# A change to a kernel

A Trainium2 kernel in raw Bass for eight cores. Each change is traced through the code before it is run; then its result is given, and at the end why.

## The inputs

From the reference program:

~~~python
kernel_name = 'mk_macaron_d1_jaxref_r8_2299a0'
~~~

The reference program's inputs, by name, type and shape, before any split over the cores:

~~~text
L0_attn_x: float32 [4, 1024, 128]
L0_attn_Wq: float32 [128, 128]
L0_attn_bq: float32 [128]
L0_attn_Wk: float32 [128, 128]
L0_attn_bk: float32 [128]
L0_attn_Wv: float32 [128, 128]
L0_attn_bv: float32 [128]
L0_attn_Wo: float32 [128, 128]
L0_attn_bo: float32 [128]
L0_ffn_Wg: float32 [128, 8]
L0_ffn_bg: float32 [8]
L0_ffn_W1: float32 [8, 128, 512]
L0_ffn_b1: float32 [8, 512]
L0_ffn_W2: float32 [8, 512, 128]
L0_ffn_b2: float32 [8, 128]
~~~

## The kernel

This version passes the check below. Parts that the changes do not touch are left out, as marked.

~~~python
from contextlib import ExitStack
import numpy as np
import concourse.bass as bass
import concourse.mybir as mybir
F32 = mybir.dt.float32
F32R = mybir.dt.float32r
U32 = mybir.dt.uint32
ALU = mybir.AluOpType
ACT = mybir.ActivationFunctionType
AX = mybir.AxisListType
P = 128
D = 128
B, S = 4, 1024
CORES = 8
CORES_PER_SEQ = CORES // B
OWN = S // CORES_PER_SEQ
# ... lines 17 to 20 left out
HC = F // P
CH = 512
CT = CH // P
# ... lines 24 to 31 left out
BUSY = {("turn_xn",): 3, ("max", 0, 3): 2, ("max", 0, 4): 3, ("max", 0, 5): 3, ("place", 0): 4}
# ... lines 33 to 35 left out
UNIT = 2
LAG = 2
H, DH = 16, 8
HG = 4
G = H // HG
SLOT = P // HG
ROWS = SLOT // DH
PARTS = ROWS - 1
SUM_ROW = 1
KT = S // P
QT = OWN // P
HALF = 512
PAIR = 2
RING = 7
QUERY, KEY, QUERY_SWAPPED, KEY_SWAPPED, VALUE = range(5)
MATS = 5
ATT_LOADS = 6 + G
# ... lines 53 to 57 left out
def wait(eng, sem, n):
    if n > 0:
        eng.wait_ge(sem, n)
def three_pass(pe, out, lhs, rhs, start, stop, passes=range(3)):
    pairs = ((0, 0), (1, 0), (0, 1))
    for n in passes:
        a, b = pairs[n]
        ins = pe.matmul(out, lhs[a], rhs[b], start=start and n == 0, stop=stop and n == len(pairs) - 1)
    return ins
# ... lines 67 to 69 left out
    def sb(self, name, shape, dt=F32):
        return self.ctx.enter_context(self.nc.sbuf_tensor(f"{self.tag}_{name}", shape, dt))
    def psum(self, name, shape):
        return self.ctx.enter_context(self.nc.psum_tensor(f"{self.tag}_{name}", shape, F32))
    def sem(self, name):
        return self.ctx.enter_context(self.nc.semaphore(f"{self.tag}_{name}"))
class Kept:
    def __init__(self, nc, ctx):
        k = Scope(nc, ctx, "kept")
        self.x_all = k.sb("x_all", [P, TILES * D])
# ... lines 80 to 94 left out
        self.raw = [self.region[:, 0:OWN], self.region[:, OWN:OWN + S]]
        self.xn_others = self.region[:, 3 * F:4 * F]
        self.att_w_raw = self.region[:, (W_RING // 2) * 2 * F:][:, 0:MATS * D].rearrange("p (m d) -> p m d", m=MATS)
        self.att_w = [k.sb(f"att_w_{p}", [P, MATS, D], F32R) for p in ("hi", "lo")]
        self.wo = k.sb("wo", [P, G, D])
        self.b_qk = k.sb("b_qk", [P, MATS])
        self.b_v = k.sb("b_v", [P, 1])
        self.wo_flat = k.sb("wo_flat", [P, D])
        self.b_o = k.sb("b_o", [P, D])
        self.rope = k.sb("rope", [P, 2, S])
        self.xn = k.sb("xn", [P, QT, D])
        self.att_stats = k.sb("att_stats", [P, QT, 6])
        self.att_mean_var = k.sb("att_mean_var", [P, QT, 2])
        self.att_var_eps = k.sb("att_var_eps", [P, QT])
        self.att_rstd = k.sb("att_rstd", [P, QT])
        self.high = [k.sb("high_q", [P, OWN], F32R), k.sb("high_k", [P, S], F32R)]
        self.low = [k.sb("low_q", [P, OWN], F32R), k.sb("low_k", [P, S], F32R)]
        self.first_query = k.sb("first_query", [P, OWN], F32R)
        self.spread = k.sb("spread", [P, ROWS + HG * (P + SLOT)], F32R)
        self.max_rows = k.sb("max_rows", [P, HG])
        self.neg_max_part = k.sb("neg_max_part", [P, 2, QT, HG])
# ... lines 116 to 131 left out
def part(h):
    return slice(h * OWN, (h + 1) * OWN)
def att_statistics(dve, kept, h):
    base = 2 * QT * h
    for t in range(QT):
        at = slice(h * OWN + t * P, h * OWN + (t + 1) * P)
        dve.bn_stats(kept.att_stats[:, t, :], kept.x_all[:, at]).then_inc(kept.ln_step, 1)
    dve.wait_ge(kept.ln_step, base + QT)
    for t in range(QT):
        dve.bn_aggr(kept.att_mean_var[:, t, :], kept.att_stats[:, t, :]).then_inc(kept.ln_step, 1)
    dve.wait_ge(kept.ln_step, base + 2 * QT)
# ... lines 143 to 146 left out
def att_normalise(dve, kept, h):
    dve.wait_ge(kept.rstd_ready, h + 1)
    for t in range(QT):
        at = slice(h * OWN + t * P, h * OWN + (t + 1) * P)
# ... lines 151 to 156 left out
def rotate(dve, kept, m, h, made, swapped, filled, read):
    a, b = kept.xn[:, :, :].rearrange("p t d -> p (t d)"), kept.raw[m][:, part(h)]
    high = kept.high[m][:, part(h)]
    for table, (out, bank, w) in enumerate(((a, made, m), (b, swapped, m + 2))):
        dve.wait_ge(*filled[table])
        dve.scalar_tensor_tensor(out, bank, kept.b_qk[:, w:w + 1], kept.rope[:, table, part(h)],
                                 ALU.add, ALU.mult).then_inc(read[table][0], 1)
    for sem, n in read:
# ... lines 165 to 175 left out
def fill_spread(pool, kept):
    pool.memset(kept.spread[:, :].bitcast(F32), 0.0).then_inc(kept.spread_filled, 1)
    pool.wait_ge(kept.spread_filled, 1)
    out = kept.spread[:, ROWS:].rearrange("p (j c) -> p j c", j=HG)[:, :, 0:SLOT:ROWS]
    pool.tensor_copy(out, kept.ident[:, 0:HG * DH].rearrange("p (j d) -> p j d", j=HG)).then_inc(kept.spread_filled, 1)
def spread(kept, j, r):
    return kept.spread[:, j * P + ROWS - r:(j + 1) * P + ROWS - r]
def place_queries(sp, kept, out, g, done):
    rows = slice(g * P // ROWS, (g + 1) * P // ROWS)
    for r, p in enumerate((kept.high, kept.high, kept.low)):
        sp.dma_start(out[r::ROWS, :].bitcast(F32), p[QUERY][rows, :].bitcast(F32)).then_inc(done, 16)
def place_keys(sp, kept, out, g, j, h, done, low_waited=None):
    rows = slice((g * HG + j) * DH, (g * HG + j + 1) * DH)
    for r, p in ((0, kept.high), (2, kept.high), (1, kept.low)):
        if p is kept.low and low_waited is not None:
            sp.wait_ge(*low_waited)
        sp.dma_start(out[j * SLOT + r:(j + 1) * SLOT:ROWS, j, :].bitcast(F32),
                     p[KEY][rows, part(h)].bitcast(F32)).then_inc(done, 16)
def ffn_phase(nc, tag, kept, n_tokens, ffn, first, c_dram, out_dram):
# ... lines 195 to 198 left out
    with ExitStack() as ctx:
        ph = Scope(nc, ctx, tag)
# ... lines 201 to 283 left out
        UNITS = HC // UNIT
# ... lines 285 to 296 left out
        def _(sp):
# ... lines 298 to 306 left out
            if first:
                sp.dma_start(x_all[:, 0:CH].rearrange("p (t d) -> p t d", d=D),
# ... lines 309 to 312 left out
                for e in range(E):
# ... lines 314 to 316 left out
                    sp.dma_start(w_raw[:, e % W_RING, F:2 * F].rearrange("p (c d) -> p c d", d=D),
# ... lines 318 to 321 left out
                    if e == 2:
                        sp.dma_start(x_all[:, CH:].rearrange("p (t d) -> p t d", d=D),
# ... lines 324 to 331 left out
                sp.dma_start(kept.wo_flat[:, :], ffn["Wo"]).then_inc(kept.att_loaded, 16)
                sp.dma_start(kept.b_o[:, :], ffn["b_o"].partition_broadcast(P)).then_inc(kept.att_loaded, 16)
                for g in range(G):
                    sp.dma_start(kept.wo[0::ROWS, g, :], ffn["Wo"][g * P // G:(g + 1) * P // G, :]).then_inc(kept.att_loaded, 16)
# ... lines 336 to 348 left out
            else:
# ... lines 350 to 353 left out
                sp.dma_start(out_dram.rearrange("(t p) d -> p t d", p=P),
                             x_all[:, tokens(0)].rearrange("p (t d) -> p t d", d=D)).then_inc(stored, 16)
                sp.wait_ge(stored, 16)
        @block.gpsimd
        def _(pool):
            if first:
                pool.memset(kept.wo[:, :, :], 0.0).then_inc(filled, 1)
# ... lines 361 to 381 left out
        def _(dve):
            steps = [0]
            def step(ins):
                ins.then_inc(dve_step, 1)
# ... lines 386 to 450 left out
            def hidden_low(i, n):
                dve.wait_ge(hi_ready, UNITS * i + (n + 1))
# ... lines 453 to 484 left out
            def body(k, first_chunk, last):
                for e in range(E):
# ... lines 487 to 505 left out
                    for n in range(UNITS):
# ... lines 507 to 515 left out
                    if first and last and e == 3:
                        att_normalise(dve, kept, 0)
                        dve.wait_ge(bias_filled, 1)
                        dve.tensor_tensor(kept.b_o[:, :], kept.b_o[:, :], g_bank[:, 0:D], ALU.add).then_inc(bias_added, 1)
# ... lines 520 to 531 left out
                    if first and first_chunk and e + SPLIT_AHEAD == E:
                        dve.tensor_copy(kept.own_keys, slot_rows(kept, OWN)).then_inc(kept.first_filled, 1)
                        last_rows = ident.rearrange("p (j d r) -> p j d r", j=HG, r=ROWS)[:, :, :, ROWS - 1]
# ... lines 535 to 559 left out
        def _(act):
# ... lines 561 to 571 left out
            def gelu(k, e, n):
                i = k * E + e
                if i >= H_RING:
                    act.wait_ge(lo_ready, UNITS * (i - H_RING) + n + 1)
# ... lines 576 to 597 left out
            def body(k, first_chunk, last):
                for e in range(E):
# ... lines 600 to 602 left out
                    for n in range(UNITS):
# ... lines 604 to 606 left out
                        if first and last and (e, n) == (4, UNITS - 1):
# ... lines 608 to 613 left out
                        if not last and (e, n) == (E - 1, UNITS - 1):
                            gate_out(k + 1, t_use("gate", k))
            bodies(body)
            for n in range(UNITS):
                hidden_high(LAST, n)
        @block.tensor
        def _(pe):
            def turn(n, ins_of):
                wait(pe, t_drained, n)
                for t in range(CT):
                    ins = ins_of(t)
                ins.then_inc(t_filled, 1)
# ... lines 626 to 634 left out
            def logits(k, n):
                pe.wait_ge(t_drained, n + 1)
                for t in range(CT):
                    ins = pe.matmul(g_ps[:, t, :], xn_whole[:, t * P:(t + 1) * P], kept.wg[:, :], start=False, stop=t == CT - 1)
                ins.then_inc(g_filled, 1)
# ... lines 640 to 660 left out
            def second_product(i):
                e = i % E
                wait(pe, y_scaled, i - 1)
                for c in range(HC):
                    if c % UNIT == 0:
                        pe.wait_ge(lo_ready, UNITS * i + c // UNIT + 1)
                    at = slice(F + c * P, F + (c + 1) * P)
                    ins = three_pass(pe, y_ps[:, i % 2, :], [w_hi[:, e, at], w_lo[:, e, at]],
                                     [h_hi[:, i % 2, c, :], h_lo[:, i % 2, c, :]], c == 0, c == HC - 1)
                ins.then_inc(w2_done, 1)
            if first:
                pe.wait_ge(filled, FILLED)
                keep_busy(pe, h_ps[:, 0, :], kept.wo[:, 0, :], kept.wo[:, :, :].rearrange("p t c -> p (t c)"), BUSY_FFN[0])
# ... lines 674 to 678 left out
            turn_xn(0, t_use("xn", -1))
            if first:
                pe.wait_ge(w_high_act, 1)
            keep_busy(pe, h_ps[:, 0, :], kept.w_hi[:, 0, 0:P], kept.w_hi[:, 0, 0:CH], BUSY_LOGITS)
            logits(0, t_use("xn", -1))
            keep_busy(pe, h_ps[:, 0, :], kept.w_hi[:, 0, 0:P], kept.w_hi[:, 0, 0:CH], 0 if first else BUSY_HIDDEN)
            if first:
                pe.wait_ge(b_ready, 1)
            pe.wait_ge(xhi_ready, 1)
            def body(k, first_chunk, last):
                for e in range(E):
                    i = k * E + e
                    if first and first_chunk:
                        pe.wait_ge(w_split, e + 1)
                    if not first_chunk and e == 0:
                        pe.wait_ge(xlo_ready, k + 1)
                    first_product(k, e)
                    if first_chunk and e == GATE_AT:
                        turn_gate(0, t_use("gate", -1))
                    if not last and e == E - 1:
                        turn_gate(k + 1, t_use("gate", k))
                    if not first_chunk and e == LAG:
                        turn_result(k - 1)
                    if first and last and e == 4:
                        pe.wait_ge(kept.xn_ready, QT)
                        turn(t_use("att_xn", NCH), lambda t: pe.transpose(t_ps[:, t * P:(t + 1) * P], kept.xn[:, t, :], ident))
                    if first and last and e == 2:
                        pe.wait_ge(kept.att_loaded, 16 * ATT_LOADS)
                        pe.wait_ge(logit_read, NCH)
                        pe.matmul(g_bank[:, 0:D], kept.b_v[:, :].to_broadcast([P, P]), kept.wo_flat[:, :], start=True,
                                  stop=True).then_inc(bias_filled, 1)
                    if first and last and e in (5, 6):
                        m, what = ((KEY, "att_key"), (QUERY, "att_query"))[e - 5]
                        pe.wait_ge(kept.att_w_split, 2)
                        pe.wait_ge(bias_added, 1)
                        pe.wait_ge(t_drained, t_use(what, NCH))
                        wait(pe, logit_read, NCH)
                        wait(pe, swapped_read, e - 5)
                        project(pe, kept, t_ps[:, :], m, 0).then_inc(t_filled, 1)
                        project(pe, kept, g_bank[:, :], m + 2, 0).then_inc(swapped_filled, 1)
                    if i >= LAG:
                        second_product(i - LAG)
                    if not last and e == 1:
                        turn_xn(k + 1, t_use("xn", k))
                    if not last and e == 3:
                        logit_bias(k + 1)
                        logits(k + 1, t_use("xn", k))
            def own_maximum(n):
                if n == 0:
                    pe.wait_ge(kept.query_placed[0], 16 * PARTS)
                    pe.wait_ge(gelu_done, HC * NCH * E)
                    pe.wait_ge(kept.own_placed[0], 16 * PARTS)
                for q in (2 * n, 2 * n + 1):
                    ins = pe.matmul(h_ps[:, q, :], kept.first_query[:, q * P:(q + 1) * P], kept.own_keys[:, 0, :],
                                    start=True, stop=True)
                ins.then_inc(own_max_filled, 1)
            bodies(body)
            second_product(LAST - 1)
            if first:
                for n in range(OWN_FIRST):
                    own_maximum(n)
            second_product(LAST)
            turn_result(NCH - 1)
def attention_phase(nc, tag, kept):
    x_all, ident = kept.x_all, kept.ident
    with ExitStack() as ctx:
        ph = Scope(nc, ctx, tag)
        BLOCKS = OWN // SLOT
        DEN_STEPS = 4
        SLOTS = (RING + 1) // 2
        query = [kept.first_query, ph.sb("query", [P, OWN], F32R)]
        query_max = ph.sb("query_max", [P, 2, OWN], F32R)
        key_more = ph.sb("key", [P, 4, HG, OWN], F32R)
        keys = [(kept.own_keys, key_more[:, 0]), (key_more[:, 1], key_more[:, 2]), (kept.xn_keys, key_more[:, 3])]
        value = ph.sb("value", [P, KT, H, SLOT])
        neg_max_part = kept.neg_max_part
        neg_max = ph.sb("neg_max", [P, QT, HG])
        max_cols = ph.sb("max_cols", [P, QT, P])
        prob = kept.region[:, :].rearrange("p (k j s) -> p k j s", k=2, j=HG)
        head_sum = ph.sb("head_sum", [P, 2, OWN])
# ... lines 759 to 764 stand in the diff
        query_filled = ph.sem("query_filled")
        exp_loaded = ph.sem("exp_loaded")
        filled = ph.sem("filled")
        key_filled = [ph.sem(f"key_filled{n}") for n in range(len(keys))]
        key_zeroed = ph.sem("key_zeroed")
        value_filled = ph.sem("value_filled")
        values_filled = ph.sem("values_filled")
        pro_filled = ph.sem("pro_filled")
        pro_drained = [ph.sem(f"pro_drained{n}") for n in range(SLOTS)]
        own_placed, query_placed = kept.own_placed, kept.query_placed
        a_filled = ph.sem("a_filled")
        a_drained = ph.sem("a_drained")
        bo_added = ph.sem("bo_added")
        key_placed = [ph.sem(f"key_placed{j}") for j in range(HG)]
        max_joined = ph.sem("max_joined")
        max_ready = ph.sem("max_ready")
        s_filled = ph.sem("s_filled")
        exp_done = ph.sem("exp_done")
        o_done = ph.sem("o_done")
        sum_ready = ph.sem("sum_ready")
        den_step = ph.sem("den_step")
# ... lines 786 to 791 stand in the diff
        EXPS = PAIR * POS
        def unit(u):
            j, rest = divmod(u, 2 * QT)
            return j, rest // 2, rest % 2
        PAIRS_OF_MAX = HG * QT // 2
        start = [("max", 0, 1), ("turn_xn",), ("max", 0, 2), ("max", 0, 3), ("project",), ("max", 0, 4), ("max", 0, 5)]
        start += [("place", 0), ("max", 0, 6), ("place", 1), ("max", 0, 7)]
        start += [("max", 1, n) for n in range(PAIRS_OF_MAX)] + [("turn_max",)]
        readers = {"project": 2, "place": 2, "values": 2}
        start_slot = {u: (1, 3, 0)[n % 3] for n, u in enumerate(start)}
        start_slot[("values",)] = 2
        def start_banks(u):
            return all_ps[:, 2 * start_slot[u]:2 * start_slot[u] + 2, :]
        def start_drained(u):
            return pro_drained[start_slot[u]]
        def start_count(u):
            if u == ("values",):
                return readers["values"]
            return sum(readers.get(v[0], 1) for v in start[:start.index(u) + 1] if start_slot[v] == start_slot[u])
        def start_place(u):
            return start.index(u) + 1
        def placed(t):
            return 16 * PARTS * (0, 1, 3, 5)[t]
        S_RING = RING // 2
# ... lines 816 to 824 stand in the diff
            for p in range(POS):
                at_once = 3 - p % 2 if g == 0 and p < 12 else 2
                if g == G - 2 and not coming:
# ... lines 828 to 835 stand in the diff
        early = a_order[:EARLY]
        later_uses = [[[use for use in uses if use not in early] for uses in group] for group in a_uses]
        def place(t, u):
            return a_order.index((t, u))
        def a_bank(n):
            return ring_ps[:, n % A_RING, :]
        def s_bank(n):
            return ring_ps[:, A_RING + n % S_RING, :]
        WIDE = RING // PAIR
# ... lines 845 to 859 stand in the diff
            sp.wait_ge(query_filled, 1)
            place_queries(sp, kept, query[1], 1, query_placed[1])
            sp.wait_ge(kept.low_ready[KEY], 2)
            sp.wait_ge(key_filled[1], 2)
            both = key_more[:, 1:3]
            for j in range(HG):
                rows = slice((HG + j) * DH, (HG + j + 1) * DH)
# ... lines 867 to 872 stand in the diff
                    if t < G:
                        if t < len(keys):
                            sp.wait_ge(key_filled[t], 2 * HG)
                        else:
                            sp.wait_ge(s_filled, EXPS * (t - len(keys) + 1))
                        sp.wait_ge(key_placed[j], placed(t - 1))
                        for h in range(2):
                            place_keys(sp, kept, keys[t % len(keys)][h], t, j, h, key_placed[j])
# ... lines 881 to 886 stand in the diff
            att_root(pool, kept, 1)
            pool.wait_ge(kept.xn_ready, 2 * QT)
            for h in range(2):
                at = slice(h * QT, (h + 1) * QT)
                pool.memset(value[:, at, :, :], 0.0).then_inc(value_filled, 1)
                pool.wait_ge(value_filled, 2 * h + 1)
                pool.memset(value[:, at, :, SUM_ROW:SUM_ROW + 1], 1.0).then_inc(value_filled, 1)
            pool.memset(max_cols[:, :, :], 0.0).then_inc(filled, 1)
            def fill(out):
                pool.memset(out.bitcast(F32), 0.0).then_inc(key_zeroed, 1)
            pool.wait_ge(kept.low_ready[KEY], 2)
            fill(keys[2][1])
            pool.wait_ge(values_filled, 1)
            fill(keys[2][0])
            pool.wait_ge(key_zeroed, 2)
            for j in range(HG):
                for n in range(2):
                    pool.memset(keys[2][n][j * SLOT:(j + 1) * SLOT, j, :].bitcast(F32), 1.0).then_inc(key_filled[2], 1)
            pool.wait_ge(key_filled[2], 2 * HG)
            x = x_all[:, part(0)].rearrange("p (t d) -> p t d", d=D)
            pool.tensor_tensor(x, x, kept.b_o[:, :].unsqueeze(1).to_broadcast([P, QT, D]), ALU.add).then_inc(bo_added, 1)
            for s in range(G - 1):
                pool.wait_ge(den_step, DEN_STEPS * (s + 1))
                pool.tensor_tensor(head_sum[:, s % 2, :], head_sum[:, s % 2, :], den_back[:, :], ALU.mult).then_inc(head_scaled, 1)
        @block.vector
        def _(dve):
            def start_maximum(h, n):
                u = ("max", h, n)
                j, q = divmod(2 * n, QT)
                dve.wait_ge(pro_filled, start_place(u))
                dve.tensor_reduce(neg_max_part[:, h, q:q + 2, j], start_banks(u), AX.X, ALU.max,
                                  negate=True).then_inc(start_drained(u), 1)
            def maximum(t, u):
                n = place(t, u)
                if u == 0:
                    dve.wait_ge(max_ready, t)
                dve.wait_ge(a_filled, n + 1)
                j, q, h = unit(u)
                dve.tensor_reduce(neg_max_part[:, h, q, j:j + 1], a_bank(n), AX.X, ALU.max,
                                  negate=True).then_inc(a_drained, 1)
            cols = max_cols[:, :, :].rearrange("p q (j c) -> p q j c", c=SLOT)
            def max_columns(t):
                for out in (neg_max[:, :, :], cols[:, :, :, ROWS - 1].bitcast(F32R)):
                    dve.tensor_tensor(out, neg_max_part[:, 0], neg_max_part[:, 1], ALU.min).then_inc(max_joined, 1)
                dve.wait_ge(max_joined, 2 * (t + 1))
                dve.tensor_tensor(cols[:, :, :, 2 * ROWS - 1], neg_max[:, :, :], cols[:, :, :, ROWS - 1],
                                  ALU.subtract).then_inc(max_ready, 1)
            def queries_with_max(t, bank, drained):
                dve.tensor_tensor(query_max[:, t % 2, :], query[t % 2][:, :].bitcast(F32), bank, ALU.add).then_inc(drained, 1)
            def den(s, n):
                dve.wait_ge(den_step, DEN_STEPS * s + n)
                blocks = block_sum[:, :, :]
                if n == 0:
                    if s < G - 1:
                        dve.wait_ge(sum_ready, s + 1)
                    else:
                        dve.wait_ge(o_done, KT * G)
                    ins = dve.transpose(blocks.rearrange("p b c -> p (b c)"), head_sum[:, s % 2, :] if s < G - 1 else o_ps[:, :])
                elif n == 1:
                    ins = dve.reciprocal(den_r[:, :], block_sum[:, :, SUM_ROW])
                elif n == 2:
                    ins = dve.tensor_copy(blocks, den_r[:, :].unsqueeze(2).to_broadcast([P, BLOCKS, SLOT]))
                elif n == 3:
                    wait(dve, head_scaled, s)
                    ins = dve.transpose(den_back[:, :], blocks.rearrange("p b c -> p (b c)"))
                ins.then_inc(den_step, 1)
            att_statistics(dve, kept, 1)
            start_maximum(0, 1)
            att_normalise(dve, kept, 1)
            start_maximum(0, 2)
            start_maximum(0, 3)
            start_maximum(0, 4)
            u = ("project",)
            rotate(dve, kept, KEY, 1, start_banks(u)[:, 0, :], start_banks(u)[:, 1, :],
                   [(pro_filled, start_place(u))] * 2, [(start_drained(u), start_count(u) - 1), (start_drained(u), start_count(u))])
            for n in range(5, PAIRS_OF_MAX):
                start_maximum(0, n)
            for n in range(PAIRS_OF_MAX):
                start_maximum(1, n)
            for n in range(PAIRS_OF_MAX - 3, PAIRS_OF_MAX):
                dve.wait_ge(start_drained(("max", 1, n)), start_count(("max", 1, n)))
            dve.wait_ge(filled, 1)
            max_columns(0)
            for t, u in early[:EARLY_READ]:
                maximum(t, u)
            turn = ("turn_max",)
            dve.wait_ge(pro_filled, start_place(turn))
            queries_with_max(0, start_banks(turn)[:, 0, :], start_drained(turn))
            for t, u in early[EARLY_READ:]:
                maximum(t, u)
            def add_output(bank, done):
                dve.wait_ge(bo_added, 1)
                dve.tensor_tensor(x_all[:, part(0)], x_all[:, part(0)], bank, ALU.add).then_inc(done, 1)
            for g in range(G):
                for p in range(POS):
                    for t, u in later_uses[g][p]:
# ... lines 983 to 1006 stand in the diff
            dve.wait_ge(out_added, 1)
            for q, at in enumerate(tiles):
                dve.wait_ge(out_done, q + 2)
                dve.tensor_tensor(x_all[:, at], x_all[:, at], out_tile(s, q), ALU.add).then_inc(out_added, 1)
        @block.scalar
        def _(act):
            act.activation(den_r[0:1, 0:1], kept.ones_row[0:1, 0:1], ACT.Exp).then_inc(exp_loaded, 1)
            u = ("turn_xn",)
            act.wait_ge(pro_filled, start_place(u))
            act.activation(kept.xn_others, start_banks(u)[:, 0, :], ACT.Copy).then_inc(start_drained(u), 1)
            for h in range(2):
                act.activation(keys[1][h], slot_rows(kept, OWN), ACT.Copy).then_inc(key_filled[1], 1)
            def take_keys(j):
                u = ("place", j // 2)
                act.wait_ge(pro_filled, start_place(u))
                act.wait_ge(kept.max_rows_filled, 1)
                act.activation(keys[0][1][:, j, :], start_banks(u)[:, j % 2, :], ACT.Identity,
                               bias=kept.max_rows[:, j:j + 1]).then_inc(start_drained(u), 1)
            def take_values(h):
                u = ("values",)
                act.wait_ge(values_filled, h + 1)
                act.wait_ge(value_filled, 2 * (h + 1))
                act.activation(value[:, h * QT:(h + 1) * QT, :, 0::ROWS],
                               start_banks(u)[:, h, :].rearrange("p (t h d) -> p t h d", t=QT, h=H), ACT.Copy).then_inc(start_drained(u), 1)
            take_values(0)
            for j in range(HG):
                take_keys(j)
            take_values(1)
# ... lines 1035 to 1041 stand in the diff
                    k, pair = divmod(p, PAIRS)
                    wait(act, o_done, g * KT + (k - 1))
                    if g < G - 1:
                        for n in range(PAIR):
                            act.wait_ge(s_filled, g * EXPS + (PAIR * p + n + 1))
                            act.activation(prob[:, k % 2, pair * PAIR + n, :], s_bank(g * EXPS + PAIR * p + n), ACT.Exp,
                                           scale=SCALE).then_inc(exp_done, 1)
                    else:
                        heads = slice(pair * PAIR, (pair + 1) * PAIR)
                        act.wait_ge(s_filled, g * EXPS + (PAIR * p + PAIR))
                        act.activation(prob[:, k % 2, heads, :], wide_bank(p), ACT.Exp,
                                       scale=SCALE).then_inc(exp_done, PAIR)
                    if p == SUMS_AT and g > 0:
                        take_sums(g - 1)
        @block.tensor
        def _(pe):
            def busy(out, n):
                keep_busy(pe, out, kept.w_hi[:, 0, 0:P], kept.w_hi[:, 0, 0:OWN], n)
            def make(u):
                first, second = start_banks(u)[:, 0, :], start_banks(u)[:, 1, :]
                wait(pe, start_drained(u), start_count(u) - readers.get(u[0], 1))
                busy(first, BUSY.get(u, 0))
                if u[0] == "turn_xn":
                    pe.wait_ge(kept.xn_ready, 2 * QT)
                    for t in range(QT):
                        ins = pe.transpose(first[:, t * P:(t + 1) * P], kept.xn[:, t, :], ident)
                elif u[0] == "project":
                    pe.wait_ge(start_drained(("turn_xn",)), start_count(("turn_xn",)))
                    project(pe, kept, first, KEY, 1)
                    ins = project(pe, kept, second, KEY_SWAPPED, 1)
                elif u[0] == "place":
                    heads = (2 * u[1], 2 * u[1] + 1)
                    pe.wait_ge(kept.spread_filled, 2)
                    pe.wait_ge(kept.high_ready[KEY], 2)
                    for j in heads:
                        for r in (0, 2):
                            pe.matmul((first, second)[j % 2], spread(kept, j, r), kept.high[KEY][:, part(1)], start=r == 0, stop=False)
                    pe.wait_ge(kept.low_ready[KEY], 2)
                    for j in heads:
                        ins = pe.matmul((first, second)[j % 2], spread(kept, j, 1), kept.low[KEY][:, part(1)], start=False, stop=True)
                elif u[0] == "max":
                    j, q = divmod(2 * u[2], QT)
                    if q == 0:
                        if u[1] == 0:
                            pe.wait_ge(own_placed[j], 16 * PARTS)
                        else:
                            placing = ("place", j // 2)
                            pe.wait_ge(start_drained(placing), start_count(placing) - 1 + j % 2)
                    for n, out in enumerate((first, second)):
                        ins = pe.matmul(out, query[0][:, (q + n) * P:(q + n + 1) * P], keys[0][u[1]][:, j, :], start=True, stop=True)
                elif u[0] == "turn_max":
                    pe.wait_ge(max_ready, 1)
                    for q in range(QT):
                        ins = pe.transpose(first[:, q * P:(q + 1) * P], max_cols[:, q, :], ident)
                ins.then_inc(pro_filled, 1)
            def value_tile(n):
                h, t = divmod(n, QT)
                u = ("values",)
                out = start_banks(("values",))[:, h, t * D:(t + 1) * D]
                at = slice(n * P, (n + 1) * P)
                if h == 1:
                    ins = pe.matmul(out, kept.xn_others[:, t * P:(t + 1) * P], kept.att_w_raw[:, VALUE, :], start=True, stop=True)
                else:
                    ins = three_pass(pe, out, [kept.xn_t[:, p, at] for p in range(2)], [w[:, VALUE, :] for w in kept.att_w], True, True)
                if t == QT - 1:
                    ins.then_inc(values_filled, 1)
            def maximum(t, u):
                n = place(t, u)
                j, q, h = unit(u)
                wait(pe, a_drained, n - A_RING + 1)
                if u == 0:
                    pe.wait_ge(query_placed[t % 2], 16 * PARTS * (t // 2 + 1))
                if (q, h) == (0, 0):
                    pe.wait_ge(key_placed[j], placed(t))
                pe.matmul(a_bank(n), query[t % 2][:, q * P:(q + 1) * P], keys[t % len(keys)][h][:, j, :],
                          start=True, stop=True).then_inc(a_filled, 1)
            def turn_max(t):
                n = place(t, TURN)
                wait(pe, a_drained, n - A_RING + 1)
                pe.wait_ge(max_ready, t + 1)
                for q in range(QT):
                    ins = pe.transpose(a_bank(n)[:, q * P:(q + 1) * P], max_cols[:, q, :], ident)
                ins.then_inc(a_filled, 1)
            def take(use):
# ... lines 1126 to 1135 stand in the diff
                if i == 0:
                    if g == 0:
                        pe.wait_ge(start_drained(("values",)), start_count(("values",)))
                        pe.wait_ge(start_drained(("turn_max",)), start_count(("turn_max",)))
                    else:
                        pe.wait_ge(a_drained, place(g, TURN) + 1)
                if g < G - 1:
                    wait(pe, exp_done, g * EXPS + i - S_RING + 1)
                    out = s_bank(g * EXPS + i)
                else:
                    if n == 0:
                        pe.wait_ge(exp_done, g * EXPS + PAIR * max(p - WIDE + 1, 0))
                    out = wide_bank(p)[:, n, :]
                pe.matmul(out, keys[g % len(keys)][k // QT][:, pair * PAIR + n, k % QT * P:(k % QT + 1) * P], query_max[:, g % 2, :],
                          start=True, stop=True).then_inc(s_filled, 1)
            def sums(g, k):
                pe.wait_ge(exp_done, g * EXPS + HG * (k + 1))
                if k == 0:
                    wait(pe, sum_ready, g)
                for j in range(HG):
# ... lines 1156 to 1170 stand in the diff
                    for n in range(QT):
                        value_tile(n)
                if u[0:2] == ("max", 1) and u[2] < QT:
                    value_tile(QT + u[2])
            for n, use in enumerate(early):
                u = ("max", 1, PAIRS_OF_MAX - 2 + n // 2)
                pe.wait_ge(start_drained(u), start_count(u))
                take(use)
            make(start[-1])
            for g in range(G):
                for p in range(POS):
                    k, pair = divmod(p, PAIRS)
                    for n in range(PAIR):
                        score(g, p, n)
                        for use in later_uses[g][p][n:n + 1]:
                            take(use)
                    for use in later_uses[g][p][PAIR:]:
                        take(use)
                    if p == 0 and g > 0:
# ... lines 1190 to 1200 stand in the diff
        c_dram = [nc.dram_tensor(f"combine_weights{n}", (E, CH), F32, kind="Internal").ap() for n in range(3)]
        ffn_phase(nc, "ffn1", kept, S, a, True, c_dram[0:2], None)
        attention_phase(nc, "attn", kept)
        ffn_phase(nc, "ffn2", kept, OWN, a, False, c_dram[2:], out)
def constants():
    c = np.zeros((P, C_END), np.float32)
    c[:, C_ID:C_ID + P] = np.eye(P)
    c[:, C_IOTA:C_IOTA + CT * E] = np.tile(np.arange(E), CT)
    c[:, C_MB2] = np.arange(P) // E == 1
    c[:, C_SLOT:C_SLOT + HG] = np.arange(P)[:, None] // SLOT == np.arange(HG)
    return c
def token_order(core):
    return np.roll(np.arange(S), -OWN * (core % CORES_PER_SEQ))
def rotary_table(order):
    freq = 1.0 / 10000.0 ** (np.arange(0, DH, 2) / DH)
    freqs = np.concatenate((freq, freq))[::2]
    angle = order[None, :] * np.repeat(freqs, 2)[:, None]
    sign = np.where(np.arange(DH) % 2, 1, -1)[:, None]
    table = np.stack((np.cos(angle), sign * np.sin(angle)), axis=1)
    return np.tile(table, (H, 1, 1)).reshape(P, 2 * S).astype(np.float32)
def shared_arrays(inputs):
    a = {n: np.ascontiguousarray(inputs["L0_ffn_" + n]) for n in ("Wg", "bg", "W1", "b1", "W2", "b2")}
    swapped = np.arange(D) ^ 1
    q, k, v = (inputs["L0_attn_W" + n] for n in "qkv")
    a["W"] = np.stack((q, k, q[:, swapped], k[:, swapped], v))
    q, k, v = (inputs["L0_attn_b" + n] for n in "qkv")
    a["b_qk"] = np.stack((q, k, q[swapped], k[swapped], v), axis=1)
    a["b_v"] = np.ascontiguousarray(inputs["L0_attn_bv"])
    a["b_o"] = np.ascontiguousarray(inputs["L0_attn_bo"])
    a["Wo"] = np.ascontiguousarray(inputs["L0_attn_Wo"])
    a["constants"] = constants()
    return a
def core_arrays(x, core):
    order = token_order(core)
    return {"x": np.ascontiguousarray(x[core // CORES_PER_SEQ][order]), "rope": rotary_table(order)}
def kernel(**inputs):
    import concourse.bacc as bacc
    from concourse.bass_utils import run_bass_kernel_spmd
    nc = bacc.Bacc("TRN2", target_bir_lowering=False, num_devices=1)
    inputs = {n: np.asarray(v) for n, v in inputs.items()}
    shared = shared_arrays(inputs)
    arrays = [shared | core_arrays(inputs["L0_attn_x"], core) for core in range(CORES)]
    args = {n: nc.dram_tensor(f"in_{n}", v.shape, mybir.dt.from_np(v.dtype), kind="ExternalInput").ap()
            for n, v in arrays[0].items()}
    out = nc.dram_tensor("out_0", (OWN, D), F32, kind="ExternalOutput").ap()
    program(nc, args, out)
    r = run_bass_kernel_spmd(nc, [{f"in_{n}": v for n, v in a.items()} for a in arrays], core_ids=list(range(CORES)))
    return np.concatenate([r.results[core]["out_0"] for core in range(CORES)]).reshape(B, S, D)
~~~

## The check

Each version is built for the chip and then run in the instruction-level simulator with its race detector on. The run must end, and the outputs must be finite and agree with the reference within bounds. A version can fail by a data race, a semaphore race, a deadlock, NaN or inf, wrong values, a read of memory that it has not written, or a refusal by the build. The simulator fills memory that was never written with NaN and refuses most reads of bytes that still belong to an earlier tile.

## Change 1, to the kernel above

~~~diff
--- before.py
+++ after.py
@@ -759,6 +759,7 @@
         block_sum = ph.sb("block_sum", [P, BLOCKS, SLOT])
         den_r = ph.sb("den_r", [P, BLOCKS])
         den_back = ph.sb("den_back", [P, OWN])
+        packed = ph.sb("packed", [(G - 1) * P // G, OWN])
         all_ps = ph.psum("all_ps", [P, RING + 1, OWN])
         ring_ps = all_ps[:, 0:RING, :]
         o_ps = all_ps[:, RING, :]
@@ -786,6 +787,7 @@
         out_added = ph.sem("out_added")
         head_scaled = ph.sem("head_scaled")
         out_done = ph.sem("out_done")
+        packed_done = [ph.sem(f"packed_done{s}") for s in range(G - 1)]
         UNITS = HG * QT * 2
         PAIRS = HG // PAIR
         POS = PAIRS * KT
@@ -816,9 +818,9 @@
         A_RING = RING - S_RING
         SUMS_AT = 1
         DEN_AT = range(2, 2 + DEN_STEPS)
-        OUTPUT_AT, LAST_OUTPUT_AT = 9, POS - 1
+        OUTPUT_AT = POS - 1
         TURN_AT = POS - 2
-        TURN, OUTPUT = UNITS, UNITS + 1
+        TURN = UNITS
         a_uses = [[[] for p in range(POS)] for g in range(G)]
         coming = [(t, u) for t in range(1, G) for u in range(UNITS)]
         for g in range(G - 1):
@@ -828,8 +830,6 @@
                     at_once = 0
                 a_uses[g][p] = [coming.pop(0) for n in range(at_once)]
             a_uses[g][TURN_AT].append((g + 1, TURN))
-            if g > 0:
-                a_uses[g][OUTPUT_AT].append((g, OUTPUT))
         assert not coming
         EARLY, EARLY_READ = 4, 2
         a_order = [use for g in range(G) for p in range(POS) for use in a_uses[g][p]]
@@ -845,15 +845,7 @@
         def wide_bank(p):
             return ring_ps[:, p % WIDE * PAIR:(p % WIDE + 1) * PAIR, :]
         def out_tile(s, q):
-            if s == G - 1:
-                return ring_ps[:, q, 0:D]
-            bank = a_bank(place(s + 1, OUTPUT)) if s < G - 2 else ring_ps[:, RING - 1, :]
-            return bank[:, q * D:(q + 1) * D]
-        def wait_output(eng, s):
-            if s < G - 2:
-                eng.wait_ge(a_filled, place(s + 1, OUTPUT) + 1)
-            else:
-                eng.wait_ge(out_done, s - (G - 2) + 1)
+            return ring_ps[:, q, 0:D] if s == G - 1 else ring_ps[:, RING - 1, q * D:(q + 1) * D]
         block = ctx.enter_context(nc.Block())
         @block.sync
         def _(sp):
@@ -867,6 +859,9 @@
                 for r, p in enumerate((kept.high, kept.low, kept.high)):
                     sp.dma_start(both[j * SLOT + r:(j + 1) * SLOT:ROWS, :, j, :].bitcast(F32),
                                  p[KEY][rows, :].bitcast(F32).rearrange("p (h s) -> p h s", h=2)).then_inc(key_placed[j], 16)
+            def pack(s):
+                sp.wait_ge(head_scaled, s + 1)
+                sp.dma_start(packed[s * P // G:(s + 1) * P // G, :], head_sum[0::ROWS, s % 2, :]).then_inc(packed_done[s], 16)
             for g in range(G):
                 t = g + 2
                 for j in range(HG):
@@ -881,6 +876,8 @@
                 if g < 2:
                     sp.wait_ge(s_filled, EXPS * g + 2)
                     place_queries(sp, kept, query[g % 2], g + 2, query_placed[g % 2])
+                if g > 0:
+                    pack(g - 1)
         @block.gpsimd
         def _(pool):
             pool.memset(query[1][:, :].bitcast(F32), 0.0).then_inc(query_filled, 1)
@@ -983,24 +980,21 @@
                         n = place(t, u)
                         if u < UNITS:
                             maximum(t, u)
-                        elif u == TURN:
+                        else:
                             dve.wait_ge(a_filled, n + 1)
                             queries_with_max(t, a_bank(n), a_drained)
-                        else:
-                            dve.wait_ge(a_filled, n + 1)
-                            add_output(a_bank(n), a_drained)
                         if u == UNITS - 1:
                             dve.wait_ge(a_drained, place(t, u) + 1)
                             max_columns(t)
                     if p in DEN_AT and g > 0:
                         den(g - 1, p - DEN_AT[0])
-            wait_output(dve, G - 2)
+            dve.wait_ge(out_done, 1)
             add_output(ring_ps[:, RING - 1, :], out_added)
             s = G - 1
             for n in range(DEN_STEPS):
                 den(s, n)
             dve.wait_ge(den_step, DEN_STEPS * G)
-            wait_output(dve, s - 2)
+            dve.wait_ge(packed_done[s - 2], 16)
             tiles = [slice(q * P, (q + 1) * P) for q in range(QT)]
             for at in tiles:
                 dve.tensor_tensor(head_sum[:, s % 2, at], o_ps[:, at], den_back[:, at], ALU.mult).then_inc(head_scaled, 1)
@@ -1035,7 +1029,7 @@
             def take_sums(s):
                 act.wait_ge(o_done, KT * (s + 1))
                 if s >= 2:
-                    wait_output(act, s - 2)
+                    act.wait_ge(packed_done[s - 2], 16)
                 act.activation(head_sum[:, s % 2, :], o_ps[:, :], ACT.Copy).then_inc(sum_ready, 1)
             for g in range(G):
                 for p in range(POS):
@@ -1126,10 +1120,8 @@
                 t, u = use
                 if u < UNITS:
                     maximum(t, u)
-                elif u == TURN:
+                else:
                     turn_max(t)
-                else:
-                    output(t - 1)
             def score(g, p, n):
                 k, pair = divmod(p, PAIRS)
                 i = PAIR * p + n
@@ -1156,15 +1148,19 @@
                     ins = pe.matmul(o_ps[j * SLOT:(j + 1) * SLOT, :], value[:, k, g * HG + j, :], prob[:, k % 2, j, :],
                                     start=k == 0, stop=k == KT - 1)
                 ins.then_inc(o_done, 1)
-            def output(s):
-                if s < G - 2:
-                    pe.wait_ge(a_drained, place(s + 1, OUTPUT) - A_RING + 1)
+            def packed_outputs():
+                for done in packed_done:
+                    pe.wait_ge(done, 16)
                 for q in range(QT):
-                    pe.wait_ge(head_scaled, s + 1 + (q if s == G - 1 else 0))
-                    ins = pe.matmul(out_tile(s, q), head_sum[:, s % 2, q * P:(q + 1) * P], kept.wo[:, s, :],
+                    ins = pe.matmul(out_tile(0, q), packed[:, q * P:(q + 1) * P], kept.wo_flat[0:(G - 1) * P // G, :],
                                     start=True, stop=True)
-                    if s == G - 1 or q == QT - 1:
-                        ins.then_inc(out_done if s >= G - 2 else a_filled, 1)
+                ins.then_inc(out_done, 1)
+            def last_outputs():
+                s = G - 1
+                for q in range(QT):
+                    pe.wait_ge(head_scaled, s + 1 + q)
+                    pe.matmul(out_tile(s, q), head_sum[:, s % 2, q * P:(q + 1) * P], kept.wo[:, s, :],
+                              start=True, stop=True).then_inc(out_done, 1)
             for u in start[:-1]:
                 make(u)
                 if u == ("max", 0, 1):
@@ -1190,11 +1186,11 @@
                         sums(g - 1, KT - 1)
                     if k >= 1 and pair == PAIRS - 1:
                         sums(g, k - 1)
-                    if (g, p) == (G - 1, LAST_OUTPUT_AT):
-                        output(g - 1)
+                    if (g, p) == (G - 1, OUTPUT_AT):
+                        packed_outputs()
             sums(G - 1, KT - 1)
             busy(ring_ps[:, RING - 2, :], BUSY_DEN)
-            output(G - 1)
+            last_outputs()
 def program(nc, a, out):
     with ExitStack() as ctx:
         kept = Kept(nc, ctx)
~~~

### Trace

1. The hunks, in order.
- `packed = ph.sb("packed", [(G - 1) * P // G, OWN])`: a new SBUF tensor, [96, 512] F32, 2 KiB per partition.
- `packed_done`: three new semaphores.
- `OUTPUT_AT, LAST_OUTPUT_AT` become `OUTPUT_AT = POS - 1`. `OUTPUT` goes, and with it the append that put it in `a_uses`, so `a_order` gets shorter.
- `out_tile` keeps bank 6 of the ring (columns q*128) and banks 0..3 for s = 3. `wait_output` goes.
- SP gets `pack(s)`, a DMA from `head_sum[0::ROWS, s % 2, :]` to 32 rows of `packed`, called for g = 1..3.
- DVE drops the OUTPUT branch and replaces two `wait_output` calls.
- ACT `take_sums` waits on `packed_done[s - 2]`.
- PE `take` loses a branch. `output` splits into `packed_outputs` (g = 3, p = 15) and `last_outputs`.

2. Constants: H=16, DH=8, HG=4, G=4, SLOT=32, ROWS=4, PARTS=3, KT=8, QT=4, PAIR=2, RING=7, S_RING=3, A_RING=4, PAIRS=2, POS=16, EXPS=32. `packed` grows the phase by 2048 bytes per partition. Several `Kept` and `Scope` allocations are left out, so the SBUF total cannot be formed. The count of semaphores is likewise not formed.

3. Does the packed product equal the three old products? Old: `head_sum[:, s % 2, ...]` times `kept.wo[:, s, :]`, with wo zeroed by `pool.memset(kept.wo[:, :, :], 0.0)` and loaded by `kept.wo[0::ROWS, g, :]` from Wo rows g*32..g*32+31. Only partitions 0,4,...,124 count; partition 4i meets Wo row 32s+i. New: `pack(s)` sends partition 4i to `packed` row 32s+i, and `wo_flat[0:96]` holds Wo rows 0..95 from `sp.dma_start(kept.wo_flat[:, :], ffn["Wo"])`. Example: s=1, i=9 gives row 41 on both sides. K is 96 on both operands, both start at partition 0, both are F32, and the output is [128, 128]. The sum over s = 0..2 is taken inside the contraction, so one addition to `x_all` suffices. The values agree.

4. Is `wo_flat` ready and intact? It is its own tensor, `k.sb("wo_flat", [P, D])`. PE waited for `kept.att_loaded, 16 * ATT_LOADS` in the first phase before using it, with ATT_LOADS = 10: a full-count wait. No printed line writes it later. Closed.

5. Does each DMA read finished data? Pool runs `head_sum *= den_back` and increments `head_scaled` once per s = 0..2; `pack(s)` waits `head_scaled, s + 1`, i.e. 1, 2, 3. Could another increment satisfy the last one? DVE also increments `head_scaled`, four times, but only after `den(3, 3)`, which does `wait(dve, head_scaled, s)` with s = 3, followed by `den_step, 16`. So values 1..3 come from Pool alone. The wait has one meaning.

6. Is `head_sum` overwritten while the DMA reads it? ACT `take_sums(2)` writes half 0 after `act.wait_ge(packed_done[s - 2], 16)`, i.e. packed_done[0]. DVE's scaled write for s = 3 goes to half 1 after `dve.wait_ge(packed_done[s - 2], 16)`, i.e. packed_done[1]. Half 0 is not written again after `pack(2)`. The older DVE transpose read and Pool's in-place write precede the DMA through `den_step` and `head_scaled`, so the same wait covers them. Each semaphore has exactly one DMA. The Trainium skill's DMA page says only the full 16 means all data has landed, and every wait here is 16. Closed.

7. Does SP hang? g=0: key and query placement for t=2, no pack. g=1: t=3 waits `s_filled, EXPS * 1` = 32, places keys, then waits `s_filled` 34, places queries, then `pack(0)` waits head_scaled 1. That comes from `take_sums(0)` at g=1, p=1, den steps at p=2..5 and Pool. Nothing SP still owes is needed for them, since group 3's keys and queries are already issued before `pack(0)`. g=2: t=4 places nothing, `pack(1)`. g=3: `pack(2)`.
ACT at g=3, p=1 waits packed_done[0], set in group 1. No cycle.

8. Does PE hang at g=3, p=15? `packed_outputs` waits all three semaphores. packed_done[2] needs head_scaled 3, den_step 12, and DVE `den(2, 0..3)` at p=2..5 of g=3; that needs sum_ready 3, from ACT after p=1, needing o_done 24. `sums(g - 1, KT - 1)` issues these on PE at p=0 of g=3. All precede p=15 on PE. DVE has no `later_uses` in group 3, as `coming` is dealt out over groups 0..2. Closed.

9. Is bank 6 free for the packed product? In groups 0..2 `s_bank(n)` is ring bank 4 + n%3; n = 95 lies in bank 6. In group 3, `wide_bank(p)` covers banks 0..5. PE at g=3 with n == 0 has waited `exp_done >= 96 + ...`, so exp 95 is done before p=15. Four matmuls write disjoint 128-column pieces with `start=True`. The Trainium skill's PSUM page says this clears bits and not data, and nothing accumulates there. The increment is on the last matmul, and matmuls complete in program order by the TensorE page. DVE waits `out_done, 1` before reading. Later PE work goes to o_ps, bank 5 and banks 0..3. Closed.

10. Counts on `out_done`: packed gives 1, `last_outputs` gives 2..5. DVE waits `out_done, q + 2`: 2, 3, 4, 5. Matching. `head_scaled` waits there are 4..7, and DVE adds four to 3. Banks 0..3 are released because `sums(3, 7)` waits `exp_done` 128 first.

11. Does the shorter a_order unbalance the ring? Each remaining use still increments `a_filled` once (PE) and `a_drained` once (DVE), in the same order; `place` recomputes n for every wait, and reuse waits `n - A_RING + 1`. Group 3 opens with `a_drained, place(3, TURN) + 1`; that TURN, at p=14 of g=2, is the last entry, so banks 0..3 are empty. The early four entries are maxima and unchanged.

12. `add_output` is called once, waits `bo_added` and increments `out_added` by 1, followed by `dve.wait_ge(out_added, 1)`. Removing the two earlier additions leaves no unguarded write of `x_all`. In the printed attention code no use of `OUTPUT`, `LAST_OUTPUT_AT`, `wait_output` or `output(` survives.

13. DMA legality: source [32, 512] with the partition stride in dim 0, destination [32, 512] contiguous rows, both F32 on SP, no cast. That keeps the page's rule that partitions come from dim 0. All 96 rows of `packed` are written before PE reads them.

14. No fault remains. The riskiest new access is the DMA read of `head_sum` against its next writer, closed by the `packed_done[s - 2]` waits on ACT and DVE. The residual doubt is the SBUF total, which the printed lines do not fix. The forecast is a pass.

Verdict before the run: it passes the check (chance of passing: 88 in 100).

### Result

The version passed the check. It also gave the right result on a Trainium2 chip.

## Why change 1 passed

A near version failed with a semaphore race:

~~~text
SemaphoreRace: Activation (I-2167) waits for semaphore $198 attn_packed_done >= 16, which can be met by SP (I-1513) (incremented it to 16) and also by SP (I-1515) (incremented it to 32): on hardware the wait may pass after either.
~~~

From that version to this one:

~~~diff
--- before.py
+++ after.py
@@ -788,5 +788,5 @@
         head_scaled = ph.sem("head_scaled")
         out_done = ph.sem("out_done")
-        packed_done = ph.sem("packed_done")
+        packed_done = [ph.sem(f"packed_done{s}") for s in range(G - 1)]
         UNITS = HG * QT * 2
         PAIRS = HG // PAIR
@@ -862,5 +862,5 @@
             def pack(s):
                 sp.wait_ge(head_scaled, s + 1)
-                sp.dma_start(packed[s * P // G:(s + 1) * P // G, :], head_sum[0::ROWS, s % 2, :]).then_inc(packed_done, 16)
+                sp.dma_start(packed[s * P // G:(s + 1) * P // G, :], head_sum[0::ROWS, s % 2, :]).then_inc(packed_done[s], 16)
             for g in range(G):
                 t = g + 2
@@ -995,5 +995,5 @@
                 den(s, n)
             dve.wait_ge(den_step, DEN_STEPS * G)
-            dve.wait_ge(packed_done, 16 * (s - 1))
+            dve.wait_ge(packed_done[s - 2], 16)
             tiles = [slice(q * P, (q + 1) * P) for q in range(QT)]
             for at in tiles:
@@ -1030,5 +1030,5 @@
                 act.wait_ge(o_done, KT * (s + 1))
                 if s >= 2:
-                    act.wait_ge(packed_done, 16 * (s - 1))
+                    act.wait_ge(packed_done[s - 2], 16)
                 act.activation(head_sum[:, s % 2, :], o_ps[:, :], ACT.Copy).then_inc(sum_ready, 1)
             for g in range(G):
@@ -1150,5 +1150,6 @@
                 ins.then_inc(o_done, 1)
             def packed_outputs():
-                pe.wait_ge(packed_done, 16 * (G - 1))
+                for done in packed_done:
+                    pe.wait_ge(done, 16)
                 for q in range(QT):
                     ins = pe.matmul(out_tile(0, q), packed[:, q * P:(q + 1) * P], kept.wo_flat[0:(G - 1) * P // G, :],
~~~

The easiest place to break is the reuse of `head_sum`. `pack(s)` reads half `s % 2` by DMA, and a DMA finishes long after SP issues it. ACT's `take_sums(2)` rewrites half 0, and DVE's last scaling rewrites half 1. Each writer waits for the DMA that read its half: `act.wait_ge(packed_done[s - 2], 16)` with s = 2 names `packed_done[0]`, and `dve.wait_ge(packed_done[s - 2], 16)` with s = 3 names `packed_done[1]`. Each semaphore receives one increment of 16 in all, so 16 has one meaning.

The near version put all three DMAs on one `packed_done`. Its message names the ACT wait for >= 16, which SP's I-1513 (to 16) or I-1515 (to 32) could meet; these are the first two `pack` DMAs, since nothing else adds to `packed_done`. SP's `pack(1)` waits for `head_scaled` 2 but never for the first DMA's completion. The DMA page of the Trainium skill states the rule: with two DMAs in flight on one semaphore, the later one's early engine completions can fill the count before the earlier has fully landed. One semaphore per pack removes that.

PE's packed product waits for all three at 16 before it reads `packed`, and `wo_flat` already holds the matching rows of Wo.

The trace in hindsight. The forecast was right. Step 6 decided it: each half's next writer waits for its own pack, and "Each semaphore has exactly one DMA" is the line the near version lacks. Steps 3, 8 and 9 close the values, PE's waits and bank 6; recounted, they hold, with 12 den steps before `head_scaled` 3 and score 95 in bank 6. The pass settles the open SBUF total of steps 2 and 14, and the count of semaphores, for this build; the chip run also gave the right result.

To carry over. When a change moves a consumer onto DMAs issued in turn and a wait must mean one particular DMA, check that every later DMA's increment of the same semaphore is ordered after that wait or after the increments that the wait counts; otherwise give each its own.
